# A change to a kernel

A Trainium2 kernel in raw Bass. Each change is traced through the code before it is run; then its result is given, and at the end why.

## The inputs

From the reference program:

~~~python
kernel_name = 'mk_dlrm_tower_d1_rec_r8_613f3c'
~~~

The reference program's inputs, by name, type and shape:

~~~text
dense_ctx: float32 [2048, 16]
ids: int32 [2048, 32]
tbl_0: float32 [12500, 16]
tbl_1: float32 [125000, 16]
tbl_2: float32 [1250, 16]
tbl_3: float32 [1250, 16]
tbl_4: float32 [1000, 16]
tbl_5: float32 [1250, 16]
tbl_6: float32 [1250, 16]
tbl_7: float32 [1000, 16]
tbl_8: float32 [12500, 16]
tbl_9: float32 [1250, 16]
tbl_10: float32 [1250, 16]
tbl_11: float32 [1000, 16]
tbl_12: float32 [12500, 16]
tbl_13: float32 [1000, 16]
tbl_14: float32 [1250, 16]
tbl_15: float32 [12500, 16]
tbl_16: float32 [12500, 16]
tbl_17: float32 [125000, 16]
tbl_18: float32 [1000, 16]
tbl_19: float32 [12500, 16]
tbl_20: float32 [1000, 16]
tbl_21: float32 [1250, 16]
tbl_22: float32 [1000, 16]
tbl_23: float32 [125000, 16]
tbl_24: float32 [12500, 16]
tbl_25: float32 [12500, 16]
tbl_26: float32 [1000, 16]
tbl_27: float32 [1000, 16]
tbl_28: float32 [1250, 16]
tbl_29: float32 [1000, 16]
tbl_30: float32 [125000, 16]
tbl_31: float32 [1000, 16]
W_top1: float32 [208, 512]
b_top1: float32 [512]
W_top2: float32 [512, 256]
b_top2: float32 [256]
W_top3: float32 [256, 1]
L0_rec_W0: float32 [32, 32, 64]
L0_rec_W1: float32 [32, 64, 64]
L0_rec_W2: float32 [32, 64, 64]
~~~

## The kernel

This version passes the check below. Lines that stand in the diff are not repeated here, as marked.

~~~python
import concourse.bass as bass
from concourse import mybir
from contextlib import ExitStack
BATCH, FIELDS, DIM, HID = 2048, 32, 16, 64
P = 128
BLOCK = P
BLOCKS = BATCH // BLOCK
BANK = 512
GROUP_D = BANK // BLOCK
GROUPS = DIM // GROUP_D
STEP = 2 * BANK
STEPS_PER_BLOCK = GROUPS // 2
COLS = DIM * BLOCK
FIELD_GROUP = P // DIM
FIELD_GROUPS = FIELDS // FIELD_GROUP
SCRATCH_DMAS = 2
DUP = 2 * FIELDS
DELTAS = [(1, 2), (2, 4), (9, 2), (0, 4), (16, 4)]
SYMMETRIC = 3
T0 = len(DELTAS)
T1 = FIELDS // 2
LOAD = 4
LOADS = T1 // LOAD
assert LOAD == 4
POOL_EVERY = 4
# ... lines 26 to 37 stand in the diff
    F32, I32 = mybir.dt.float32, mybir.dt.int32
    ALU, ACT, AX = mybir.AluOpType, mybir.ActivationFunctionType, mybir.AxisListType
    scratch = nc.dram_tensor("x0_rows", (BLOCKS, DUP, COLS), F32, kind="Internal")
    def x0_rows(block, row, column, pattern):
        return bass.AP(scratch, block * (DUP * COLS) + (row * COLS + column), pattern)
    ctx = ExitStack()
    with ctx:
        def sb(name, shape, dt=F32):
            return ctx.enter_context(nc.sbuf_tensor(name, shape, dt))
        def pb(name, shape, dt=F32):
            return ctx.enter_context(nc.psum_tensor(name, shape, dt))
        def sem(name):
            return ctx.enter_context(nc.semaphore(name))
        ident = sb("ident", [P, P])
        fold = sb("fold", [P, HID])
        w0 = sb("w0", [P, T0, HID])
        w0_mirror = sb("w0_mirror", [P, SYMMETRIC, HID])
        wk = [sb("w1_sb", [P, T1, HID]), sb("w2_sb", [P, T1, HID])]
        wt1 = sb("wt1", [P, 2, TOP1])
        wt2 = sb("wt2", [P, TOP1 // P, TOP2])
        wt3 = sb("wt3", [P, TOP2 // P, 1])
# ... lines 59 to 105 stand in the diff
        y_done, y_ready = sem("y_done"), sem("y_ready")
        LAST = BLOCKS - 1
# ... lines 108 to 141 stand in the diff
                sp.dma_start(dst, src).then_inc(w_in, 16)
# ... lines 143 to 196 stand in the diff
            pool.wait_ge(ident_ready, 1)
            nc.gpsimd.affine_select(out=ident[:, :], in_=ident[:, :], compare_op=ALU.not_equal, fill=1.0, base=0,
                                    pattern=[[-1, P]], channel_multiplier=1).then_inc(ident_ready, 1)
            pool.wait_ge(idx_first_in, 16)
            for f in range(FIELDS):
                gather(f, idx_first[:, f:f + 1], first_gathered)
            for n, base in enumerate((0, -HID)):
# ... lines 204 to 261 stand in the diff
            nc.vector.tensor_tensor(out=w0[:, 0:SYMMETRIC, :], in0=w0[:, 0:SYMMETRIC, :], in1=w0_mirror[:, :, :],
                                    op=ALU.add).then_inc(w0_ready, 1)
            def layer0(step, parity):
                dve.wait_ge(quad_in, 16 * (step + 1))
                for t in range(T0):
                    dve.wait_ge(rot_in[t], 16 * (step + 1))
                    if not (isinstance(step, int) and step * T0 + t < RING_0):
# ... lines 269 to 319 stand in the diff
                if n < 2:
                    for operand, ready in ((xp[n], xp_ready[n]), (xs[n], xs_ready[n])):
                        for ab in range(2):
                            for dst in (0, HID):
                                ins = nc.scalar.activation(operand[dst:dst + HID, ab * BANK:(ab + 1) * BANK],
                                                           acc[bank][HID * ab:HID * ab + HID, :], ACT.Relu)
                        ins.then_inc(ready, 1)
# ... lines 327 to 393 stand in the diff
                                           z[:, ab * BANK:(ab + 1) * BANK], start=first, stop=last)
                ins.then_inc(used, 1)
            def layer0(step, parity, bank):
# ... lines 397 to 404 stand in the diff
                        contract(bank, wk[number - 1][:, j, :], zp[:, k_p, :], j == 0, j == T1 - 1, zp_used)
                        k_p += 1
                    else:
# ... lines 408 to 473 stand in the diff
    from concourse.bass_utils import run_bass_kernel_spmd
    def plain(name):
        return np.ascontiguousarray(inputs[name])
    W0 = plain("L0_rec_W0")
    m = np.arange(FIELDS)[:, None, None]
    delta = np.array([[first + by * i for first, by in DELTAS] for i in range(4)])[None, :, :]
    other = (m + delta) % FIELDS
    arrays = {"dense_t": np.ascontiguousarray(plain("dense_ctx").T), "ids": plain("ids")}
    for f in range(FIELDS):
        arrays[f"tbl_{f}"] = plain(f"tbl_{f}")
    arrays["w0a"] = np.ascontiguousarray(W0[m, other].reshape(P, T0, HID))
    arrays["w0b"] = np.ascontiguousarray(W0[other, m][:, :, :SYMMETRIC].reshape(P, SYMMETRIC, HID))
    for n in (1, 2):
        w = plain(f"L0_rec_W{n}").reshape(T1, P, HID)
        arrays[f"w{n}"] = np.ascontiguousarray(w.transpose(1, 0, 2))
    arrays["w_top1"] = plain("W_top1")
    arrays["b_top1"] = np.ascontiguousarray(plain("b_top1").reshape(TOP1 // P, P).T)
    arrays["w_top2"] = plain("W_top2")
    arrays["b_top2"] = np.ascontiguousarray(plain("b_top2").reshape(TOP2 // P, P).T)
    arrays["w_top3"] = plain("W_top3")
    nc = bacc.Bacc("TRN2", target_bir_lowering=False, num_devices=1)
    aps = {name: nc.dram_tensor(name, a.shape, mybir.dt.from_np(a.dtype), kind="ExternalInput").ap()
           for name, a in arrays.items()}
    out = nc.dram_tensor("out", (1, BATCH), mybir.dt.float32, kind="ExternalOutput").ap()
    build(nc, aps["dense_t"], aps["ids"], [aps[f"tbl_{f}"] for f in range(FIELDS)], aps["w0a"], aps["w0b"],
          aps["w1"], aps["w2"], aps["w_top1"], aps["b_top1"], aps["w_top2"], aps["b_top2"], aps["w_top3"], out)
    r = run_bass_kernel_spmd(nc, [arrays], core_ids=[0])
    return r.results[0]["out"].reshape(BATCH, 1)
~~~

## The check

Each version is built for the chip and then run in the instruction-level simulator with its race detector on. The run must end, and the outputs must be finite and agree with the reference within bounds. A version can fail by a data race, a semaphore race, a deadlock, NaN or inf, wrong values, a read of memory that it has not written, or a refusal by the build. The simulator fills memory that was never written with NaN and refuses most reads of bytes that still belong to an earlier tile.

## Change 1, to the kernel above

~~~diff
--- before.py
+++ after.py
@@ -26,12 +26,13 @@
 POOL_TILES = [j for j in range(T1) if j % POOL_EVERY == POOL_EVERY - 1]
 DVE_TILES = [j for j in range(T1) if j % POOL_EVERY != POOL_EVERY - 1]
 NV, NP = len(DVE_TILES), len(POOL_TILES)
-RING_V, RING_0, RING_P = 6, 2, NP
-EARLY = 20
-LATE = FIELDS - EARLY
+assert LOAD == POOL_EVERY
+RING_V, RING_0, RING_P = 3, 2, NP
+TWICE = T1 // 2
+PART = FIELDS // 2
 TOP1, TOP2 = 512, 256
 Z_COLS = 3 * HID
-CHUNK = BANK
+REST = Z_COLS - P
 def odd_tiles(j):
     return (j + 1) // 2
 def build(nc, dense_t, ids, tables, w0a, w0b, w1, w2, w_top1, b_top1, w_top2, b_top2, w_top3, out):
@@ -59,47 +60,51 @@
         bt1 = sb("bt1", [P, TOP1 // P])
         bt2 = sb("bt2", [P, TOP2 // P])
         idx_first = sb("idx_first", [P, FIELDS], I32)
-        idx_early = sb("idx_early", [P, EARLY], I32)
-        idx_late = sb("idx_late", [P, LATE], I32)
+        idx = [sb("idx_a", [P, PART], I32), sb("idx_b", [P, PART], I32)]
         emb = sb("emb", [P, FIELDS, DIM])
         x0t = sb("x0t", [P, FIELD_GROUPS, BLOCK])
         x0_quad = sb("x0_quad", [P, STEP])
         x0_rot = sb("x0_rot", [P, T0, STEP])
-        spread = sb("spread", [P, T1, STEP])
+        spread_twice = [sb("spread_even", [P, TWICE, STEP]), sb("spread_odd", [P, TWICE, STEP])]
+        spread_once = sb("spread_once", [P, T1 - TWICE, STEP])
+        def spread(j, parity):
+            return (spread_twice[parity], j) if j < TWICE else (spread_once, j - TWICE)
         xs = [sb("x1_sb", [P, STEP]), sb("x2_sb", [P, STEP])]
         z0 = sb("z0", [P, RING_0, STEP])
         zv = sb("zv", [P, RING_V, STEP])
         zp = sb("zp", [P, RING_P, STEP])
         act_out = [sb(f"act_out{n}", [P, STEPS_PER_BLOCK * GROUP_D, BLOCK]) for n in range(3)]
-        pooled = sb("pooled", [P, 3, BATCH])
-        top_z = spread[:, 0:1, :].rearrange("p a (t n) -> p (a t) n", t=2)
-        top_h1 = spread[:, 1:3, :].rearrange("p a (t n) -> p (a t) n", t=2)
-        top_h2 = spread[:, 3:4, :].rearrange("p a (t n) -> p (a t) n", t=2)
-        top_y = spread[0:1, 4:6, :].rearrange("p a n -> p (a n)")
-        dense = spread[:, 6:8, :].rearrange("p a n -> p (a n)")
+        pooled = sb("pooled", [P, 3, BLOCK])
+        top_z = sb("top_z", [P, 2, BLOCK])
+        top_h1 = sb("top_h1", [P, TOP1 // P, BLOCK])
+        top_h2 = sb("top_h2", [P, TOP2 // P, BLOCK])
+        top_y = sb("top_y", [1, BLOCK])
         acc = [pb("acc0", [P, BANK]), pb("acc1", [P, BANK])]
         xp = [pb("x1_ps", [P, STEP]), pb("x2_ps", [P, STEP])]
         pt = pb("pt", [P, FIELD_GROUPS, BLOCK])
-        top_ps = pb("top_ps", [P, BANK])
+        top_ps = pb("top_ps", [P, TOP1 // P, BLOCK])
         w_in = sem("w_in")
-        idx_first_in, idx_early_in, idx_late_in = sem("idx_first_in"), sem("idx_early_in"), sem("idx_late_in")
-        first_gathered, early_gathered, late_gathered = sem("first_gathered"), sem("early_gathered"), sem("late_gathered")
+        idx_first_in, idx_in = sem("idx_first_in"), [sem("idx_a_in"), sem("idx_b_in")]
+        first_gathered, gathered = sem("first_gathered"), [sem("gathered_a"), sem("gathered_b")]
         scratch_written = sem("scratch_written")
         quad_in = sem("quad_in")
         rot_in = [sem(f"rot_in{t}") for t in range(T0)]
-        full_in = [sem(f"full_in{g}") for g in range(LOADS)]
-        half_in = [sem(f"half_in{g}") for g in range(LOADS)]
-        dense_in = sem("dense_in")
-        out_written = sem("out_written")
+        full_in = [[sem(f"full_in{g}_{'even' if h == 0 else 'odd'}") for h in range(2)] if LOAD * g < TWICE
+                   else [sem(f"full_in{g}")] * 2 for g in range(LOADS)]
+        half_in = [[sem(f"half_in{g}_{'even' if h == 0 else 'odd'}") for h in range(2)] if LOAD * g < TWICE
+                   else [sem(f"half_in{g}")] * 2 for g in range(LOADS)]
+        def fills(g, b, h):
+            return 32 * (b + 1) if LOAD * g < TWICE else 32 * (2 * b + h + 1)
+        dense_in, out_written = sem("dense_in"), sem("out_written")
         ident_ready, fold_ready, w0_ready = sem("ident_ready"), sem("fold_ready"), sem("w0_ready")
-        transposed, x0t_ready = sem("transposed"), sem("x0t_ready")
+        transposed, x0t_ready = [sem("transposed_a"), sem("transposed_b")], sem("x0t_ready")
         spread_ready = sem("spread_ready")
         z0_ready, zv_ready, zp_ready = sem("z0_ready"), sem("zv_ready"), sem("zp_ready")
         z0_used, zv_used, zp_used = sem("z0_used"), sem("zv_used"), sem("zp_used")
         xp_ready = [sem("x1_ps_ready"), sem("x2_ps_ready")]
         xs_ready = [sem("x1_sb_ready"), sem("x2_sb_ready")]
         evacuated = sem("evacuated")
-        pooled_ready = [sem(f"pooled_ready{n}") for n in range(3)]
+        pooled_ready = sem("pooled_ready")
         fold_done, top_z_ready = sem("fold_done"), sem("top_z_ready")
         h1_done, h1_ready = sem("h1_done"), sem("h1_ready")
         h2_done, h2_ready = sem("h2_done"), sem("h2_ready")
@@ -108,34 +113,36 @@
         block = ctx.enter_context(nc.Block())
         @block.sync
         def _(sp):
-            def load_operands0(b, h, step):
-                sp.wait_ge(z0_ready, step * T0)
+            ids_b = ids.rearrange("(n p) f -> n p f", p=BLOCK)
+            def load_idx(part, b):
+                sp.dma_start(idx[part][:, :], ids_b[b, :, part * PART:(part + 1) * PART]).then_inc(idx_in[part], 16)
+            def load_quad(b, h):
                 sp.dma_start(x0_quad[:, :], x0_rows(b, 0, h * STEP, [[COLS, FIELDS], [0, 4], [1, STEP]])
                              ).then_inc(quad_in, 16)
-                for t, (first, by) in enumerate(DELTAS):
-                    sp.dma_start(x0_rot[:, t, :],
-                                 x0_rows(b, first, h * STEP, [[COLS, FIELDS], [by * COLS, 4], [1, STEP]])
-                                 ).then_inc(rot_in[t], 16)
+            def load_rot(b, h, t):
+                first, by = DELTAS[t]
+                sp.dma_start(x0_rot[:, t, :],
+                             x0_rows(b, first, h * STEP, [[COLS, FIELDS], [by * COLS, 4], [1, STEP]])
+                             ).then_inc(rot_in[t], 16)
             def load_spread(b, h, g):
-                for odd in range(2):
+                tiles, at = spread(LOAD * g, h)
+                for odd in (1, 0):
                     rows = HID // 2 if odd else HID
                     for field in range(2):
-                        j = LOAD * g + odd
-                        sp.dma_start(spread[HID * field:HID * field + rows, j:j + LOAD - 1:2, :],
-                                     x0_rows(b, 2 * j + field, h * STEP,
+                        sp.dma_start(tiles[HID * field:HID * field + rows, at + odd:at + odd + LOAD - 1:2, :],
+                                     x0_rows(b, 2 * (LOAD * g + odd) + field, h * STEP,
                                              [[0, rows], [4 * COLS, LOAD // 2], [1, STEP]])
-                                     ).then_inc((half_in if odd else full_in)[g], 16)
+                                     ).then_inc((half_in if odd else full_in)[g][h], 16)
             def write_scratch(b):
                 for half in range(2):
                     sp.dma_start(x0_rows(b, half * FIELDS, 0, [[BLOCK, P], [FIELD_GROUP * COLS, FIELD_GROUPS], [1, BLOCK]]),
                                  x0t[:, :, :]).then_inc(scratch_written, 16)
-            ids_b = ids.rearrange("(n p) f -> n p f", p=BLOCK)
             sp.dma_start(idx_first[:, :], ids_b[0, :, :]).then_inc(idx_first_in, 16)
-            sp.dma_start(idx_early[:, :], ids_b[1, :, 0:EARLY]).then_inc(idx_early_in, 16)
-            sp.dma_start(idx_late[:, :], ids_b[1, :, EARLY:FIELDS]).then_inc(idx_late_in, 16)
+            load_idx(0, 1)
+            load_idx(1, 1)
             for dst, src in ((w0[:, :, :], w0a), (w0_mirror[:, :, :], w0b), (wk[0][:, :, :], w1),
                              (wk[1][:, :, :], w2), (wt1[:, 0, :], w_top1[0:P, :]),
-                             (wt1[0:Z_COLS + DIM - P, 1, :], w_top1[P:Z_COLS + DIM, :]),
+                             (wt1[0:REST + DIM, 1, :], w_top1[P:Z_COLS + DIM, :]),
                              (wt2[:, :, :], w_top2.rearrange("(t p) n -> p t n", p=P)),
                              (wt3[:, 0, :], w_top3[0:P, :]), (wt3[:, 1, :], w_top3[P:2 * P, :]),
                              (bt1[:, :], b_top1), (bt2[:, :], b_top2)):
@@ -143,54 +150,75 @@
             sp.wait_ge(x0t_ready, 1)
             write_scratch(0)
             sp.wait_ge(scratch_written, 16 * SCRATCH_DMAS)
-            load_operands0(0, 0, 0)
+            load_quad(0, 0)
+            for t in range(T0):
+                load_rot(0, 0, t)
             for g in range(LOADS):
                 load_spread(0, 0, g)
-            load_operands0(0, 1, 1)
-            def half(i, h, last=False, more=True):
+            sp.wait_ge(gathered[0], 16 * PART)
+            load_idx(0, 2)
+            sp.wait_ge(z0_ready, T0)
+            load_quad(0, 1)
+            for t in range(T0):
+                load_rot(0, 1, t)
+            def half(i, h):
                 s = 2 * i + h
-                nb, nh = (i, 1) if h == 0 else (i + 1, 0)
-                if h == 1 and not last:
-                    load_operands0(i + 1, 1, 2 * i + 3)
-                if not (last and h == 1):
-                    for g in range(LOADS):
-                        sp.wait_ge(zp_used, NP * (2 * s + 1) + (g + 1))
-                        load_spread(nb, nh, g)
-                        if h == 0 and g == 0 and more:
-                            sp.wait_ge(early_gathered, 16 * EARLY * (i + 1))
-                            sp.dma_start(idx_early[:, :], ids_b[i + 2, :, 0:EARLY]).then_inc(idx_early_in, 16)
-                if h == 0 and not last:
-                    sp.wait_ge(x0t_ready, i + 2)
-                    write_scratch(i + 1)
+                next_b, next_h = (i, 1) if h == 0 else (i + 1, 0)
+                more = not (isinstance(i, int) and i >= LAST)
+                if h == 1 and not more:
+                    return
+                for g in range(TWICE // LOAD):
+                    if not (isinstance(s, int) and s == 0):
+                        sp.wait_ge(zp_used, NP * (2 * s - 1) + (g + 1))
+                    load_spread(next_b, next_h, g)
+                if h == 0:
+                    if not (isinstance(i, int) and i == 0):
+                        if not (isinstance(i, int) and i == 1):
+                            sp.wait_ge(h1_done, i - 1)
+                        sp.dma_start(top_z[REST:REST + DIM, 1, :], dense_t[:, bass.ds((i - 1) * BLOCK, BLOCK)]
+                                     ).then_inc(dense_in, 16)
+                    if not (isinstance(i, int) and i >= LAST - 1):
+                        sp.wait_ge(gathered[1], 16 * PART * (i + 1))
+                        load_idx(1, i + 2)
                     if more:
-                        sp.wait_ge(late_gathered, 16 * LATE * (i + 1))
-                        sp.dma_start(idx_late[:, :], ids_b[i + 2, :, EARLY:FIELDS]).then_inc(idx_late_in, 16)
-                    sp.wait_ge(scratch_written, 16 * SCRATCH_DMAS * (i + 2))
-                    load_operands0(i + 1, 0, 2 * i + 2)
-            with sp.Fori(0, LAST - 1) as i:
-                half(i, 0)
-                half(i, 1)
-            half(LAST - 1, 0, more=False)
-            half(LAST - 1, 1, more=False)
-            half(LAST, 0, last=True, more=False)
-            sp.wait_ge(zp_used, NP * 4 * BLOCKS)
-            sp.dma_start(dense[Z_COLS - P:Z_COLS - P + DIM, :], dense_t).then_inc(dense_in, 16)
-            for c in range(BATCH // CHUNK):
-                sp.wait_ge(y_ready, c + 1)
-                sp.dma_start(out[:, c * CHUNK:(c + 1) * CHUNK], top_y[:, c * CHUNK:(c + 1) * CHUNK]
-                             ).then_inc(out_written, 16)
-            sp.wait_ge(out_written, 16 * (BATCH // CHUNK))
+                        sp.wait_ge(x0t_ready, i + 2)
+                        write_scratch(i + 1)
+                        sp.wait_ge(scratch_written, 16 * SCRATCH_DMAS * (i + 2))
+                if more:
+                    sp.wait_ge(z0_ready, T0 * (s + 2))
+                    load_quad(i + 1, h)
+                    for t in range(2):
+                        load_rot(i + 1, h, t)
+                for g in range(TWICE // LOAD, LOADS):
+                    sp.wait_ge(zp_used, NP * (2 * s + 1) + (g + 1))
+                    load_spread(next_b, next_h, g)
+                if more:
+                    for t in range(2, T0):
+                        load_rot(i + 1, h, t)
+                if h == 1 and not (isinstance(i, int) and i >= LAST - 2):
+                    sp.wait_ge(gathered[0], 16 * PART * (i + 2))
+                    load_idx(0, i + 3)
+            half(0, 0)
+            half(0, 1)
+            with sp.Fori(1, LAST - 2) as i:
+                half(i, 0)
+                half(i, 1)
+            for i in range(LAST - 2, LAST + 1):
+                half(i, 0)
+                half(i, 1)
+            sp.wait_ge(h1_done, LAST)
+            sp.dma_start(top_z[REST:REST + DIM, 1, :], dense_t[:, LAST * BLOCK:BATCH]).then_inc(dense_in, 16)
+            sp.wait_ge(out_written, 16 * BLOCKS)
         @block.gpsimd
         def _(pool):
-            def gather(f, idx, gathered):
+            def gather(f, idx_ap, done):
                 nc.gpsimd.indirect_dma_start(emb[:, f, :], None, tables[f],
-                                             bass.IndirectOffsetOnAxis(ap=idx, axis=0)).then_inc(gathered, 16)
-            def early(f):
-                gather(f, idx_early[:, f:f + 1], early_gathered)
-            def late(f):
-                gather(EARLY + f, idx_late[:, f:f + 1], late_gathered)
-            def product(layer, run, k):
-                nc.gpsimd.tensor_tensor(out=zp[:, k, :], in0=spread[:, POOL_TILES[k], :], in1=xs[layer - 1][:, :],
+                                             bass.IndirectOffsetOnAxis(ap=idx_ap, axis=0)).then_inc(done, 16)
+            def gather_part(part, n):
+                gather(part * PART + n, idx[part][:, n:n + 1], gathered[part])
+            def product(layer, j, k, parity):
+                tiles, at = spread(j, parity)
+                nc.gpsimd.tensor_tensor(out=zp[:, k, :], in0=tiles[:, at, :], in1=xs[layer - 1][:, :],
                                         op=ALU.mult).then_inc(zp_ready, 1)
             nc.gpsimd.memset(ident[:, :], 0.0).then_inc(ident_ready, 1)
             nc.gpsimd.memset(fold[:, :], 0.0).then_inc(fold_ready, 1)
@@ -204,58 +232,48 @@
                 pool.wait_ge(fold_ready, n + 1)
                 nc.gpsimd.affine_select(out=fold[:, :], in_=fold[:, :], compare_op=ALU.not_equal, fill=1.0, base=base,
                                         pattern=[[-1, HID]], channel_multiplier=1).then_inc(fold_ready, 1)
-            pool.wait_ge(idx_early_in, 16)
-            pool.wait_ge(idx_late_in, 16)
-            pool.wait_ge(transposed, 1)
-            for f in range(EARLY - NP):
-                early(f)
-            pool.wait_ge(xs_ready[0], 1)
-            for k in range(NP):
-                pool.wait_ge(spread_ready, odd_tiles(POOL_TILES[k]))
-                product(1, 0, k)
-                early(EARLY - NP + k)
-            def half(i, h, last=False, more=True):
+            for part in range(2):
+                pool.wait_ge(idx_in[part], 16)
+                pool.wait_ge(transposed[part], 1)
+                for n in range(PART):
+                    gather_part(part, n)
+            pool.wait_ge(transposed[0], 2)
+            pool.wait_ge(idx_in[0], 32)
+            def half(i, h):
                 s = 2 * i + h
-                if h == 0 and not last:
-                    for f in range(LATE - NP):
-                        late(f)
-                if h == 1 and more:
-                    for f in range(NP, EARLY - 2 * NP):
-                        early(f)
-                for k in range(NP):
-                    if h == 0 and not last:
-                        late(LATE - NP + k)
-                    if h == 1 and more:
-                        early(EARLY - 2 * NP + k)
+                last = isinstance(i, int) and i == LAST
+                more = not (isinstance(i, int) and i >= LAST - 1)
+                if more:
+                    for n in range(PART - 2 * NP):
+                        gather_part(h, n)
+                for k, j in enumerate(POOL_TILES):
+                    if more:
+                        gather_part(h, PART - 2 * NP + k)
                     if k == 0:
                         pool.wait_ge(xs_ready[1], s + 1)
                     pool.wait_ge(zp_used, NP * (2 * s) + k + 1)
-                    product(2, 2 * s + 1, k)
+                    product(2, j, k, h)
                 if last and h == 1:
                     return
-                pool.wait_ge(xs_ready[0], s + 2)
-                for k in range(NP):
+                for k, j in enumerate(POOL_TILES):
+                    if k == 0:
+                        pool.wait_ge(xs_ready[0], s + 2)
+                    if k == NP - 1 and more and (h == 0 or not (isinstance(i, int) and i == LAST - 2)):
+                        pool.wait_ge(transposed[1 - h], i + (2 if h == 0 else 3))
+                        pool.wait_ge(idx_in[1 - h], 16 * (i + (2 if h == 0 else 3)))
                     pool.wait_ge(zp_used, NP * (2 * s + 1) + k + 1)
-                    if h == 0 and more and k == 1:
-                        pool.wait_ge(transposed, i + 2)
-                        pool.wait_ge(idx_early_in, 16 * (i + 2))
-                    if h == 1 and more and k == NP - 1:
-                        pool.wait_ge(idx_late_in, 16 * (i + 2))
-                    pool.wait_ge(spread_ready, T1 // 2 * (s + 1) + odd_tiles(POOL_TILES[k]))
-                    product(1, 2 * s + 2, k)
-                    if h == 0 and more and k > 0:
-                        if k == 1:
-                            early(0)
-                        early(k)
-                    if h == 1 and more:
-                        early(EARLY - NP + k)
-            with pool.Fori(0, LAST - 1) as i:
-                half(i, 0)
-                half(i, 1)
-            half(LAST - 1, 0, more=False)
-            half(LAST - 1, 1, more=False)
-            half(LAST, 0, last=True, more=False)
-            half(LAST, 1, last=True, more=False)
+                    pool.wait_ge(spread_ready, T1 // 2 * (s + 1) + odd_tiles(j))
+                    product(1, j, k, 1 - h)
+                    if more:
+                        gather_part(h, PART - NP + k)
+            half(0, 0)
+            half(0, 1)
+            with pool.Fori(1, LAST - 2) as i:
+                half(i, 0)
+                half(i, 1)
+            for i in range(LAST - 2, LAST + 1):
+                half(i, 0)
+                half(i, 1)
         @block.vector
         def _(dve):
             dve.wait_ge(w_in, 16 * 11)
@@ -269,51 +287,63 @@
                         dve.wait_ge(z0_used, step * T0 + (t + 1 - RING_0))
                     nc.vector.tensor_tensor(out=z0[:, (parity * T0 + t) % RING_0, :], in0=x0_quad[:, :],
                                             in1=x0_rot[:, t, :], op=ALU.mult).then_inc(z0_ready, 1)
-            def layer(number, step, run):
+            def layer(number, b, parity, run, all_tiles=False):
+                step = 2 * b + parity
                 dve.wait_ge(xp_ready[number - 1], step + 1)
-                for k, j in enumerate(DVE_TILES):
-                    if not (isinstance(run, int) and run * NV + k < RING_V):
-                        dve.wait_ge(zv_used, run * NV + (k + 1 - RING_V))
+                k = 0
+                for j in range(T1) if all_tiles else DVE_TILES:
                     if number == 1 and j % 2:
                         dve.wait_ge(spread_ready, step * (T1 // 2) + odd_tiles(j))
                     elif number == 1:
-                        dve.wait_ge(full_in[j // LOAD], 32 * (step + 1))
-                    nc.vector.tensor_tensor(out=zv[:, k % RING_V, :], in0=xp[number - 1][:, :], in1=spread[:, j, :],
-                                            op=ALU.mult).then_inc(zv_ready, 1)
+                        dve.wait_ge(full_in[j // LOAD][parity], fills(j // LOAD, b, parity))
+                    tiles, at = spread(j, parity)
+                    if j in POOL_TILES:
+                        slot, ready = zp[:, POOL_TILES.index(j), :], zp_ready
+                    else:
+                        if not (isinstance(run, int) and run * NV + k < RING_V):
+                            dve.wait_ge(zv_used, run * NV + (k + 1 - RING_V))
+                        slot, ready = zv[:, k % RING_V, :], zv_ready
+                        k += 1
+                    nc.vector.tensor_tensor(out=slot, in0=xp[number - 1][:, :], in1=tiles[:, at, :],
+                                            op=ALU.mult).then_inc(ready, 1)
             def pool_dims(n, i, runs=None):
                 dve.wait_ge(evacuated, runs or 6 * i + (3, 5, 7)[n])
-                nc.vector.tensor_reduce(out=pooled[:, n, bass.ds(i * BLOCK, BLOCK)],
-                                        in_=act_out[n][:, :, :].rearrange("p d b -> p b d"),
-                                        axis=AX.X, op=ALU.add).then_inc(pooled_ready[n], 1)
+                if n == 0 and not (isinstance(i, int) and i == 0):
+                    dve.wait_ge(fold_done, i)
+                nc.vector.tensor_reduce(out=pooled[:, n, :], in_=act_out[n][:, :, :].rearrange("p d b -> p b d"),
+                                        axis=AX.X, op=ALU.add).then_inc(pooled_ready, 1)
             layer0(0, 0)
-            layer(1, 0, 0)
-            def body(i, last=False):
+            layer(1, 0, 0, 0, all_tiles=True)
+            def body(i):
+                last = isinstance(i, int) and i == LAST
                 layer0(2 * i + 1, 1)
-                layer(2, 2 * i, 4 * i + 1)
-                layer(1, 2 * i + 1, 4 * i + 2)
+                layer(2, i, 0, 4 * i + 1)
+                layer(1, i, 1, 4 * i + 2)
                 pool_dims(0, i)
                 if not last:
                     layer0(2 * i + 2, 0)
-                layer(2, 2 * i + 1, 4 * i + 3)
+                layer(2, i, 1, 4 * i + 3)
                 pool_dims(1, i)
                 if not last:
-                    layer(1, 2 * i + 2, 4 * i + 4)
+                    layer(1, i + 1, 0, 4 * i + 4)
                 pool_dims(2, i, 6 * BLOCKS if last else None)
-            with dve.Fori(0, LAST) as i:
+            body(0)
+            with dve.Fori(1, LAST) as i:
                 body(i)
-            body(LAST, last=True)
+            body(LAST)
         @block.scalar
         def _(act):
             def copy_x0t(b):
-                act.wait_ge(transposed, b + 1)
+                act.wait_ge(transposed[1], b + 1)
                 if not (isinstance(b, int) and b == 0):
                     act.wait_ge(scratch_written, 16 * SCRATCH_DMAS * b)
                 nc.scalar.activation(x0t[:, :, :], pt[:, :, :], ACT.Copy).then_inc(x0t_ready, 1)
-            def spread_halves(step, g):
-                act.wait_ge(half_in[g], 32 * (step + 1))
+            def spread_halves(b, parity, g):
+                act.wait_ge(half_in[g][parity], fills(g, b, parity))
                 for j in range(LOAD * g + 1, LOAD * g + LOAD, 2):
+                    tiles, at = spread(j, parity)
                     for q in (0, HID):
-                        ins = nc.scalar.activation(spread[q + 32:q + 64, j, :], spread[q:q + 32, j, :], ACT.Copy)
+                        ins = nc.scalar.activation(tiles[q + 32:q + 64, at, :], tiles[q:q + 32, at, :], ACT.Copy)
                     ins.then_inc(spread_ready, 1)
             def evacuate(n, bank, consumed, count, h):
                 act.wait_ge(consumed, count)
@@ -327,67 +357,71 @@
                 nc.scalar.activation(act_out[n][:, h * GROUP_D:(h + 1) * GROUP_D, :],
                                      acc[bank][:, :].rearrange("p (d b) -> p d b", d=GROUP_D),
                                      ACT.Relu).then_inc(evacuated, 1)
+            def top_z_out(b):
+                act.wait_ge(fold_done, b + 1)
+                nc.scalar.activation(top_z[:, 0, :], top_ps[:, 0, :], ACT.Copy)
+                nc.scalar.activation(top_z[0:REST, 1, :], top_ps[0:REST, 1, :], ACT.Copy).then_inc(top_z_ready, 1)
+            def top_h1_out(b):
+                act.wait_ge(h1_done, b + 1)
+                for t in range(TOP1 // P):
+                    ins = nc.scalar.activation(top_h1[:, t, :], top_ps[:, t, :], ACT.Relu, bias=bt1[:, t:t + 1])
+                ins.then_inc(h1_ready, 1)
+            def top_h2_out(b):
+                act.wait_ge(h2_done, b + 1)
+                for t in range(TOP2 // P):
+                    ins = nc.scalar.activation(top_h2[:, t, :], top_ps[:, t, :], ACT.Relu, bias=bt2[:, t:t + 1])
+                ins.then_inc(h2_ready, 1)
+            def top_y_out(b):
+                act.wait_ge(y_done, b + 1)
+                if not (isinstance(b, int) and b == 0):
+                    act.wait_ge(out_written, 16 * b)
+                nc.scalar.activation(top_y[0:1, :], top_ps[0:1, 0, :], ACT.Copy).then_inc(y_ready, 1)
+                act.wait_ge(y_ready, b + 1)
+                act.dma_start(out[:, bass.ds(b * BLOCK, BLOCK)], top_y[0:1, :]).then_inc(out_written, 16)
             copy_x0t(0)
-            spread_halves(0, 0)
+            spread_halves(0, 0, 0)
             evacuate(0, 0, z0_used, T0, 0)
             for g in range(1, LOADS):
-                spread_halves(0, g)
-            def half(i, h, last=False):
+                spread_halves(0, 0, g)
+            def half(i, h):
                 s = 2 * i + h
+                first, last = isinstance(i, int) and i == 0, isinstance(i, int) and i == LAST
                 end = last and h == 1
                 evacuate(1, (1 + 3 * h) % 2, zp_used, NP * (2 * s + 1), h)
                 if not end:
                     evacuate(0, (2 + 3 * h) % 2, z0_used, T0 * (s + 2), 1 - h)
-                    for g in range(LOADS - 1):
-                        spread_halves(s + 1, g)
                     if h == 0 and not last:
                         copy_x0t(i + 1)
+                    for g in range(TWICE // LOAD):
+                        spread_halves(i + h, 1 - h, g)
+                if not first:
+                    (top_z_out if h == 0 else top_h2_out)(i - 1)
                 evacuate(2, (3 + 3 * h) % 2, zp_used, NP * (2 * s + 2), h)
                 if not end:
-                    spread_halves(s + 1, LOADS - 1)
-            with act.Fori(0, LAST) as i:
-                half(i, 0)
-                half(i, 1)
-            half(LAST, 0, last=True)
-            half(LAST, 1, last=True)
-            act.wait_ge(zp_used, NP * 4 * BLOCKS)
-            act.wait_ge(dense_in, 16)
-            for c in range(BATCH // CHUNK):
-                cs = slice(c * CHUNK, (c + 1) * CHUNK)
-                rows = Z_COLS - P
-                act.wait_ge(fold_done, c + 1)
-                if c > 0:
-                    act.wait_ge(h1_done, c * (TOP1 // P))
-                nc.scalar.activation(top_z[:, 0, :], acc[0][:, :], ACT.Copy)
-                nc.scalar.activation(top_z[0:rows, 1, :], acc[1][0:rows, :], ACT.Copy)
-                nc.scalar.activation(top_z[rows:rows + DIM, 1, :], dense[rows:rows + DIM, cs], ACT.Copy
-                                     ).then_inc(top_z_ready, 1)
-                for t in range(TOP1 // P):
-                    act.wait_ge(h1_done, c * (TOP1 // P) + t + 1)
-                    if c > 0 and t == 0:
-                        act.wait_ge(h2_done, c * (TOP2 // P))
-                    nc.scalar.activation(top_h1[:, t, :], xp[t // 2][:, (t % 2) * BANK:(t % 2 + 1) * BANK],
-                                         ACT.Relu, bias=bt1[:, t:t + 1]).then_inc(h1_ready, 1)
-                for t in range(TOP2 // P):
-                    act.wait_ge(h2_done, c * (TOP2 // P) + t + 1)
-                    if c > 0 and t == 0:
-                        act.wait_ge(y_done, c)
-                    nc.scalar.activation(top_h2[:, t, :], [top_ps, pt][t][:, :] if t == 0 else
-                                         pt[:, :, :].rearrange("p g b -> p (g b)"),
-                                         ACT.Relu, bias=bt2[:, t:t + 1]).then_inc(h2_ready, 1)
-                act.wait_ge(y_done, c + 1)
-                nc.scalar.activation(top_y[0:1, cs], top_ps[0:1, :], ACT.Copy).then_inc(y_ready, 1)
+                    for g in range(TWICE // LOAD, LOADS):
+                        spread_halves(i + h, 1 - h, g)
+                if not first:
+                    (top_h1_out if h == 0 else top_y_out)(i - 1)
+            half(0, 0)
+            half(0, 1)
+            with act.Fori(1, LAST) as i:
+                half(i, 0)
+                half(i, 1)
+            half(LAST, 0)
+            half(LAST, 1)
+            for stage in (top_z_out, top_h1_out, top_h2_out, top_y_out):
+                stage(LAST)
         @block.tensor
         def _(pe):
-            def transpose_block(b):
-                by_group = emb[:, :, :].rearrange("p (g m) d -> p g (m d)", g=FIELD_GROUPS)
+            by_group = emb[:, :, :].rearrange("p (g m) d -> p g (m d)", g=FIELD_GROUPS)
+            def transpose_part(part, b):
                 if not (isinstance(b, int) and b == 0):
-                    pe.wait_ge(early_gathered, 16 * EARLY * b)
-                    pe.wait_ge(late_gathered, 16 * LATE * b)
-                    pe.wait_ge(x0t_ready, b)
-                for g in range(FIELD_GROUPS):
+                    pe.wait_ge(gathered[part], 16 * PART * b)
+                    if part == 0:
+                        pe.wait_ge(x0t_ready, b)
+                for g in range(part * FIELD_GROUPS // 2, (part + 1) * FIELD_GROUPS // 2):
                     ins = nc.tensor.transpose(pt[:, g, :], by_group[:, g, :], ident[:, :])
-                ins.then_inc(transposed, 1)
+                ins.then_inc(transposed[part], 1)
             def contract(bank, weights, z, first, last, used):
                 for ab in range(2):
                     ins = nc.tensor.matmul(acc[bank][64 * ab:64 * ab + 64, :], weights,
@@ -397,8 +431,9 @@
                 for t in range(T0):
                     pe.wait_ge(z0_ready, step * T0 + (t + 1))
                     contract(bank, w0[:, t, :], z0[:, (parity * T0 + t) % RING_0, :], t == 0, t == T0 - 1, z0_used)
-            def layer(number, run, bank, between=None):
+            def layer(number, run, bank, between=()):
                 k_v = k_p = 0
+                between = dict(between)
                 for j in range(T1):
                     if j in POOL_TILES:
                         pe.wait_ge(zp_ready, run * NP + (k_p + 1))
@@ -408,66 +443,76 @@
                         pe.wait_ge(zv_ready, run * NV + (k_v + 1))
                         contract(bank, wk[number - 1][:, j, :], zv[:, k_v % RING_V, :], j == 0, j == T1 - 1, zv_used)
                         k_v += 1
-                    if j == 1 and between is not None:
-                        transpose_block(between)
+                    if j in between:
+                        work, b = between[j]
+                        work(b)
+            def top_fold(b):
+                pe.wait_ge(pooled_ready, 3 * (b + 1))
+                if not (isinstance(b, int) and b == 0):
+                    pe.wait_ge(y_ready, b)
+                nc.tensor.matmul(top_ps[0:HID, 0, :], fold[:, :], pooled[:, 0, :], start=True, stop=True)
+                nc.tensor.matmul(top_ps[HID:P, 0, :], fold[:, :], pooled[:, 1, :], start=True, stop=True)
+                nc.tensor.matmul(top_ps[0:HID, 1, :], fold[:, :], pooled[:, 2, :], start=True, stop=True
+                                 ).then_inc(fold_done, 1)
+            def top_h1_mm(b):
+                pe.wait_ge(dense_in, 16 * (b + 1))
+                pe.wait_ge(top_z_ready, b + 1)
+                for t in range(TOP1 // P):
+                    nc.tensor.matmul(top_ps[:, t, :], wt1[:, 0, t * P:(t + 1) * P], top_z[:, 0, :],
+                                     start=True, stop=False)
+                    ins = nc.tensor.matmul(top_ps[:, t, :], wt1[0:REST + DIM, 1, t * P:(t + 1) * P],
+                                           top_z[0:REST + DIM, 1, :], start=False, stop=True)
+                ins.then_inc(h1_done, 1)
+            def top_h2_mm(b):
+                pe.wait_ge(h1_ready, b + 1)
+                for u in range(TOP2 // P):
+                    for t in range(TOP1 // P):
+                        ins = nc.tensor.matmul(top_ps[:, u, :], wt2[:, t, u * P:(u + 1) * P], top_h1[:, t, :],
+                                               start=(t == 0), stop=(t == TOP1 // P - 1))
+                ins.then_inc(h2_done, 1)
+            def top_y_mm(b):
+                pe.wait_ge(h2_ready, b + 1)
+                for u in range(TOP2 // P):
+                    ins = nc.tensor.matmul(top_ps[0:1, 0, :], wt3[:, u, :], top_h2[:, u, :],
+                                           start=(u == 0), stop=(u == TOP2 // P - 1))
+                ins.then_inc(y_done, 1)
             pe.wait_ge(ident_ready, 2)
             pe.wait_ge(first_gathered, 16 * FIELDS)
-            transpose_block(0)
+            transpose_part(0, 0)
+            transpose_part(1, 0)
             pe.wait_ge(w0_ready, 1)
             layer0(0, 0, 0)
             layer(1, 0, 1)
-            def half(i, h, last=False):
+            transpose_part(0, 1)
+            def half(i, h):
                 s = 2 * i + h
+                first, last = isinstance(i, int) and i == 0, isinstance(i, int) and i == LAST
                 end = last and h == 1
                 if not end:
                     pe.wait_ge(evacuated, 3 * s + 1)
                     layer0(s + 1, 1 - h, (2 + 3 * h) % 2)
+                if h == 0 and not last:
+                    transpose_part(1, i + 1)
                 pe.wait_ge(evacuated, 3 * s + 2)
-                layer(2, 2 * s + 1, (3 + 3 * h) % 2)
+                top = [] if first else [(3, ((top_fold, top_h2_mm)[h], i - 1))]
+                layer(2, 2 * s + 1, (3 + 3 * h) % 2, top)
                 if not end:
                     pe.wait_ge(evacuated, 3 * s + 3)
-                    layer(1, 2 * s + 2, (4 + 3 * h) % 2, i + 1 if h == 0 and not last else None)
-            with pe.Fori(0, LAST) as i:
-                half(i, 0)
-                half(i, 1)
-            half(LAST, 0, last=True)
-            half(LAST, 1, last=True)
-            pe.wait_ge(evacuated, 6 * BLOCKS)
-            pe.wait_ge(fold_ready, 3)
-            for n in range(3):
-                pe.wait_ge(pooled_ready[n], BLOCKS)
-            rows = Z_COLS + DIM - P
-            for c in range(BATCH // CHUNK):
-                cs = slice(c * CHUNK, (c + 1) * CHUNK)
-                if c > 0:
-                    pe.wait_ge(top_z_ready, c)
-                nc.tensor.matmul(acc[0][0:HID, :], fold[:, :], pooled[:, 0, cs], start=True, stop=True)
-                nc.tensor.matmul(acc[0][HID:P, :], fold[:, :], pooled[:, 1, cs], start=True, stop=True)
-                nc.tensor.matmul(acc[1][0:HID, :], fold[:, :], pooled[:, 2, cs], start=True, stop=True
-                                 ).then_inc(fold_done, 1)
-                pe.wait_ge(top_z_ready, c + 1)
-                for t in range(TOP1 // P):
-                    if c > 0:
-                        pe.wait_ge(h1_ready, (c - 1) * (TOP1 // P) + t + 1)
-                    dst = xp[t // 2][:, (t % 2) * BANK:(t % 2 + 1) * BANK]
-                    nc.tensor.matmul(dst, wt1[:, 0, t * P:(t + 1) * P], top_z[:, 0, :], start=True, stop=False)
-                    nc.tensor.matmul(dst, wt1[0:rows, 1, t * P:(t + 1) * P], top_z[0:rows, 1, :],
-                                     start=False, stop=True).then_inc(h1_done, 1)
-                if c > 0:
-                    pe.wait_ge(y_ready, c)
-                for u in range(TOP2 // P):
-                    dst = top_ps[:, :] if u == 0 else pt[:, :, :].rearrange("p g b -> p (g b)")
-                    for t in range(TOP1 // P):
-                        if u == 0:
-                            pe.wait_ge(h1_ready, c * (TOP1 // P) + t + 1)
-                        ins = nc.tensor.matmul(dst, wt2[:, t, u * P:(u + 1) * P], top_h1[:, t, :],
-                                               start=(t == 0), stop=(t == TOP1 // P - 1))
-                    ins.then_inc(h2_done, 1)
-                for u in range(TOP2 // P):
-                    pe.wait_ge(h2_ready, c * (TOP2 // P) + u + 1)
-                    ins = nc.tensor.matmul(top_ps[0:1, :], wt3[:, u, :], top_h2[:, u, :],
-                                           start=(u == 0), stop=(u == TOP2 // P - 1))
-                ins.then_inc(y_done, 1)
+                    top = [] if first else [(3, ((top_h1_mm, top_y_mm)[h], i - 1))]
+                    if h == 1 and not (isinstance(i, int) and i >= LAST - 1):
+                        top.append((7, (lambda b: transpose_part(0, b), i + 2)))
+                    layer(1, 2 * s + 2, (4 + 3 * h) % 2, top)
+            half(0, 0)
+            half(0, 1)
+            with pe.Fori(1, LAST - 1) as i:
+                half(i, 0)
+                half(i, 1)
+            for i in (LAST - 1, LAST):
+                half(i, 0)
+                half(i, 1)
+            top_y_mm(LAST - 1)
+            for stage in (top_fold, top_h1_mm, top_h2_mm, top_y_mm):
+                stage(LAST)
 def kernel(**inputs):
     import numpy as np
     import concourse.bacc as bacc
~~~

### Trace

1. Hunks in order.
   - Constants: `RING_V` 6 to 3; `TWICE`=8, `PART`=16, `REST`=64.
   - Buffers: `spread` becomes `spread_twice[2]` plus `spread_once`; `pooled` holds one block; the `top_*` tiles become tensors of their own; `top_ps` is reshaped. Semaphores become per part and per parity.
   - SP: index, rot, spread and dense loads are moved.
   - Pool: `gather_part`, new waits, first layer-1 run removed.
   - DVE: `all_tiles`, `fold_done` wait.
   - ACT and PE: the top network runs per block inside the main loop; the closing chunk loops and their waits go.

2. Space, in bytes per partition.
   - ident, fold, w0, mirror: 512+256+1280+768=2816. wk 8192, wt1 4096, wt2 4096, wt3/bt1/bt2 32: 19232.
   - Indices 256, emb 2048, x0t 2048: 23584. quad 4096, rot 20480: 48160.
   - Spread 65536+32768: 146464. xs 8192, z0 8192, zv 12288, zp 16384: 191520.
   - act_out 12288, pooled 1536, top 1024+2048+1024+512: 209952.
   - The Trainium skill gives about 208 KiB usable. The margin is about 3,000 bytes, and padding of a few small tensors does not consume it. PSUM: 1+1+2+2+1+1 = 8 banks.

3. Is a spread slot reloaded while still read? Layer 1 of step s is run 2s and layer 2 is run 2s+1, with four `zp_used` increments each. For g=0,1 SP waits `NP * (2 * s - 1) + (g + 1)`: at s=1, 5 and 6, tiles 3 and 7 of layer 2 at step 0, the last user of `spread_even`. At s=0 `spread_odd` is fresh. For g=2,3 the wait at s=0 is 7 and 8, layer 2 of step 0. PE consumes tiles in order, so earlier DVE products are finished as well. Closed for s=29 by the same formula (229, 230).

4. Fill counts. Each group and half gets two DMAs, 32 per fill. For g<2 a parity semaphore is filled once per block, so `32 * (b + 1)`; for g≥2 once per step, `32 * (2 * b + h + 1)`. The next fill is issued only after its consumers have run, so no later DMA can satisfy an earlier wait. ACT copies eight odd tiles per step in order; `spread_halves(i + h, 1 - h, g)` names step s+1 for both h, matching `spread_ready`.

5. Can `zp_ready` from two engines be mixed? DVE makes the four run-0 products. Pool's first `product(2...)` waits `xs_ready[1]` ≥ 1, which ACT raises after `zp_used` ≥ 4. PE has therefore passed all four run-0 waits before Pool increments. In that first product Pool also reads tiles it never waited on through `spread_ready`; ACT issued those copies before `evacuate(1...)`, so the same wait covers them.

6. zv ring of three: NV=12, a multiple of 3, and k%3 agrees in both engines. DVE k=3 of run 0 waits `zv_used` 1; run 1 k=0 waits 10. Slot 0 last held k=9, the tenth use.

7. Gathers. Pool gathers block 1 before the loop, then part h of block i+2 in half(i,h): 8+4+4=16. half(0,0) is guarded by `transposed[0]` ≥ 2 and `idx_in[0]` ≥ 32. half(0,0) at k=3 waits `transposed[1]` ≥ 2, given before layer 2 by `transpose_part(1, 1)`, and `idx_in[1]` ≥ 32, loaded after `gathered[1]` ≥ 256. half(0,1) at k=3 waits `transposed[0]` ≥ 3, given at j=7 of the layer-1 run whose j=15 tile is this product: no cycle. `idx_in[0]` ≥ 48 comes from `load_idx(0, 3)` at the end of SP half(0,1). At i=LAST-2, h=1 neither is needed, and the condition drops them.

8. pt: `transpose_part(0, b)` waits `x0t_ready` ≥ b, so ACT has copied the previous block; part 1 follows on PE. ACT reads only after `transposed[1]` ≥ b+1. The bank is never shared between engines at one moment.

9. SP order: half(0,0) waits `x0t_ready` 2, needing layer0(1), whose quad and rot are loaded in the prologue. `z0_ready` 10 then frees quad and rot for step 2. The last three rots are loaded after groups 2,3, whose waits need only layer 2 of step 0; DVE needs them later, in layer0(2). Quad loads total 2+30=32.

10. Top network for b=i-1. `top_fold` waits `pooled_ready` 3i, given by `pool_dims(2, i-1)` ahead of body(i) on DVE, and `y_ready` i-1. ACT reaches `top_z_out` before evacuating layer 2. `top_h1_mm` at j=3 of layer 1 needs `top_z_ready` and `dense_in`, the latter issued early in SP half(i,0). ACT ends that half with `top_h1_out`; half(i,1) repeats this for h2 and y. Each ACT wait names work PE reaches without the later ACT step, so no loop arises.

11. `top_ps` is one bank. Each PE stage waits for ACT's previous read (`top_z_ready`, `h1_ready`, `h2_ready`, `y_ready`), so no PE write overlaps an ACT read. Do the repeated starts spoil data? The Trainium skill's PSUM page says a start clears bits, not data, and each accumulation pair finishes before the next start. Three folds do not accumulate.

12. Single buffers. `pooled` n=0 waits `fold_done` ≥ i; n=1,2 follow on DVE. The `top_z` dense rows 64 to 79 wait `h1_done` i-1; ACT writes rows 0 to 63. `top_y` waits `out_written` 16b, and its DMA waits `y_ready`.

13. PE's removed `pe.wait_ge(fold_ready, 3)`: who orders the fold writes? Pool writes fold before its products in its queue, and PE passes `zp_ready` values from those products before top_fold(0) in half(1,0). The TensorE page calls GPSIMD per-Q7 strict FIFO and the GPSIMD page calls completion all-core, so a finished later product implies fold is written.

14. Tail: PE runs `top_y_mm(LAST-1)` and then four stages; ACT half(LAST,1) calls h2 and y for LAST-1, then four stages. SP waits `h1_done` 15, loads dense, then `out_written` 256 = 16 stores.

15. No fault was met. The riskiest access is PE's read of `fold`, with its direct wait gone; it is closed by the later Pool `then_inc(zp_ready, 1)` that PE waits on. Next is the margin of about 3,000 bytes. The forecast is a pass.

Verdict before the run: it passes the check (chance of passing: 80 in 100).

### Result

The version passed the check.

## Why change 1 passed

A near version failed with a semaphore race:

~~~text
SemaphoreRace: SP (I-101) increments semaphore 118:half_in0 from 32 to 48 and is not ordered after Activation (I-2097)'s wait for it >= 32, which can be met by SP (I-76) (incremented it to 16), SP (I-77) (incremented it to 32) and also by SP (I-77) (incremented it to 32) and this update: on hardware the wait may pass after either.
~~~

From that version to this one (the hunks that bear on the fault; 4 others are left out):

~~~diff
--- before.py
+++ after.py
@@ -90,6 +90,10 @@
         quad_in = sem("quad_in")
         rot_in = [sem(f"rot_in{t}") for t in range(T0)]
-        full_in = [sem(f"full_in{g}") for g in range(LOADS)]
-        half_in = [sem(f"half_in{g}") for g in range(LOADS)]
+        full_in = [[sem(f"full_in{g}_{'even' if h == 0 else 'odd'}") for h in range(2)] if LOAD * g < TWICE
+                   else [sem(f"full_in{g}")] * 2 for g in range(LOADS)]
+        half_in = [[sem(f"half_in{g}_{'even' if h == 0 else 'odd'}") for h in range(2)] if LOAD * g < TWICE
+                   else [sem(f"half_in{g}")] * 2 for g in range(LOADS)]
+        def fills(g, b, h):
+            return 32 * (b + 1) if LOAD * g < TWICE else 32 * (2 * b + h + 1)
         dense_in, out_written = sem("dense_in"), sem("out_written")
         ident_ready, fold_ready, w0_ready = sem("ident_ready"), sem("fold_ready"), sem("w0_ready")
@@ -129,5 +133,5 @@
                                      x0_rows(b, 2 * (LOAD * g + odd) + field, h * STEP,
                                              [[0, rows], [4 * COLS, LOAD // 2], [1, STEP]])
-                                     ).then_inc((half_in if odd else full_in)[g], 16)
+                                     ).then_inc((half_in if odd else full_in)[g][h], 16)
             def write_scratch(b):
                 for half in range(2):
@@ -291,5 +296,5 @@
                         dve.wait_ge(spread_ready, step * (T1 // 2) + odd_tiles(j))
                     elif number == 1:
-                        dve.wait_ge(full_in[j // LOAD], 32 * (step + 1))
+                        dve.wait_ge(full_in[j // LOAD][parity], fills(j // LOAD, b, parity))
                     tiles, at = spread(j, parity)
                     if j in POOL_TILES:
@@ -334,6 +339,6 @@
                     act.wait_ge(scratch_written, 16 * SCRATCH_DMAS * b)
                 nc.scalar.activation(x0t[:, :, :], pt[:, :, :], ACT.Copy).then_inc(x0t_ready, 1)
-            def spread_halves(step, parity, g):
-                act.wait_ge(half_in[g], 32 * (step + 1))
+            def spread_halves(b, parity, g):
+                act.wait_ge(half_in[g][parity], fills(g, b, parity))
                 for j in range(LOAD * g + 1, LOAD * g + LOAD, 2):
                     tiles, at = spread(j, parity)
~~~

The easiest place to break is the early load. At s == 0 the guard `if not (isinstance(s, int) and s == 0):` lets SP issue `load_spread(next_b, next_h, g)` for g 0 and 1 with no `zp_used` wait, because `spread_odd` is still free. The memory is separate; where the earlier wait counts only the earlier load's increments, the completion count must be separate too, unless the early load is ordered after those increments.

In the near version both parities incremented `half_in[g]`, and ACT waited `32 * (step + 1)`. The message shows the result: I-76 and I-77 bring half_in0 to 32, while I-101, likely the first early odd-tile load for step 1, takes it to 48 unordered with the wait. One step-0 load and the early one could satisfy that wait. `full_in` had the same form; the message does not name it.

Here `then_inc((half_in if odd else full_in)[g][h], 16)` separates the parities, and ACT waits `half_in[g][parity]` for `fills(g, b, parity)`. The even semaphore's next fill, at s = 1, follows `zp_used` 5 for g 0 and 6 for g 1, after its consumers. Groups 2 and 3 may share one semaphore because every reload waits `zp_used` first. The earlier passing kernel was protected likewise: each reload waited `zp_used`.

The rule comes from the message; the Trainium skill's DMA page likewise warns against two in-flight DMAs sharing a semaphore.

On a chip. No chip run of this version is shown, and a pass in the simulator leaves that open.

The trace in hindsight. The forecast was right. Step 4 decided it: two DMAs, 32 per fill, a parity semaphore filled once per block for g<2, and the next fill after its consumers. Step 3 supplies the order with `zp_used` 5 and 6 at s=1.

Step 11 is false in "each accumulation pair finishes before the next start": `top_h2_mm` accumulates `TOP1 // P` = 4 matmuls per group, not a pair. Its groups still run one after another, so the finding stands.

Step 15 ranked the `fold` read and the space margin above the split semaphores, which the near run shows to be the sharper risk. Step 2's remark on padding was a guess; its total of 209952 and margin of about 3,000 recount correctly, and the build settles the fit. The simulator pass also settles the `fold` doubt for the checker only.

To carry over. When a change double-buffers a DMA target so that a load can be issued before the previous load's consumers have waited, and their wait counts only the previous load's increments, check that each buffer has its own completion semaphore, or that the early load is ordered after the previous load's increments, and that every wait's count is recomputed for that buffer's fills.
